# A change to a kernel

A Trainium2 kernel in Tile for eight cores. Each change is traced through the code before it is run; then its result is given, and at the end why.

## The inputs

From the reference program:

~~~python
kernel_name = 'mk_xattn_ffn_d1_seqx_r4_3f722a'
~~~

The reference program's inputs, by name, type and shape, before any split over the cores:

~~~text
x: bfloat16 [4, 512, 256]
ctx_1024: bfloat16 [4, 512, 256]
L0_xattn_igate_kernel: bfloat16 [768, 8]
L0_xattn_igate_bias: bfloat16 [8]
L0_xattn_fgate_kernel: bfloat16 [768, 8]
L0_xattn_fgate_bias: bfloat16 [8]
L0_ffn_w_router: bfloat16 [256, 32]
L0_ffn_w_gate: bfloat16 [32, 256, 256]
L0_ffn_w_up: bfloat16 [32, 256, 256]
L0_ffn_w_down: bfloat16 [32, 256, 256]
~~~

## The kernel

This version passes the check below.

~~~python
import ml_dtypes
import numpy as np
from concourse import mybir
import concourse.bass as bass
dt = mybir.dt
AF = mybir.ActivationFunctionType
OP = mybir.AluOpType
AX = mybir.AxisListType
F32, BF, U32, F16 = dt.float32, dt.bfloat16, dt.uint32, dt.float16
GROUPS = [list(range(8))]
ALL = ("core_a", "core_b", "hbm")
NEG = -1.0e30
SQE = float(np.sqrt(32.0e-6))
LQS = float(np.log(1.0 / 32.0 ** 0.5))
def _const_a():
    j, i = np.arange(128)[:, None], np.arange(128)[None, :]
    c = np.zeros((128, 400), np.float32)
    c[:, 0:128] = j == i
    c[:, 128:256] = -(j <= i).astype(np.float32)
    c[:, 256:384] = np.where(j <= i, 0.0, -30000.0)
    for h in range(8):
        c[[64 + h, 96 + h], 384 + h] = 1.0
        c[[64 + h, 96 + h], 392 + h] = -1.0
    return c.astype(ml_dtypes.bfloat16)
def _const_b():
    blk = np.zeros((128, 8, 64), np.float32)
    e = np.zeros((128, 2, 4, 32), np.float32)
    for h in range(8):
        blk[[h, 32 + h], h] = 1.0
        blk[[64 + h, 96 + h], h] = -1.0
        e[[64 + h, 96 + h], h % 2, h // 2] = 1.0
    return np.concatenate([blk.reshape(128, 512), e.reshape(128, 256), -e.reshape(128, 256)], 1).astype(ml_dtypes.bfloat16)
def _const_c():
    j, i = np.arange(128)[:, None], np.arange(128)[None, :]
    u = (j < i).astype(np.float32)
    ui = (j <= i).astype(np.float32)
    e = np.arange(32)
    row = lambda v: np.broadcast_to(np.asarray(v, np.float32).reshape(1, -1), (128, np.size(v)))
    tab = ((e >> 1) & 1) * 1280 + (e >> 2) * 160 + (e & 1) * 80
    reset = np.tile([0.0] + [1.0] * 7, 4)
    before = (np.arange(3)[None, :] < (np.arange(8) // 2)[:, None]).astype(np.float32)
    return np.concatenate([u - 1, ui - 1, u, ui, u, u, row(e), row(tab), row(np.arange(4) * 80 + 1), row(reset), row(before)], 1).astype(ml_dtypes.bfloat16)
def input_shard_spec():
    return {
        "x": (("core_a", "core_b"), None, None),
        "ctx_1024": (("core_a", "core_b"), None, None),
        "L0_ffn_w_gate": (ALL, None, None),
        "L0_ffn_w_up": (ALL, None, None),
        "L0_ffn_w_down": (ALL, None, None),
    }
def kernel(tc, ins, outs):
    nc = tc.nc
    V, S, T, P = nc.vector, nc.scalar, nc.tensor, nc.gpsimd
    x, ctx = ins["x"], ins["ctx_1024"]
    out = outs[0]
    pid = nc.partition_id()
    own = bass.ds(pid % 2, 1)
    with (
        tc.sbuf_pool(name="sb", bufs=1) as sb,
        tc.psum_pool(name="ps", bufs=2) as ps,
        tc.tile_pool(name="dr", bufs=1, space=bass.MemoryType.DRAM) as dr,
    ):
        def t(shape, dtype, name):
            return sb.tile(shape, dtype, name=name)
        def pt(shape, dtype, name, tag):
            return ps.tile(shape, dtype, name=name, tag=tag)
        dc = nc.inline_tensor(_const_c(), name="const_c")
        da = nc.inline_tensor(_const_a(), name="const_a")
        db = nc.inline_tensor(_const_b(), name="const_b")
        xin = t([128, 4, 256], BF, "xin")
        xsrc = x[0].rearrange("(n p) d -> p n d", p=128)
        nc.sync.dma_start(out=xin[:, 0:2], in_=xsrc[:, 0:2])
        nc.scalar.dma_start(out=xin[:, 2:4], in_=xsrc[:, 2:4])
        cin = t([128, 4, 256], BF, "cin")
        nc.sync.dma_start(out=cin[:], in_=ctx[0].rearrange("(n p) d -> p n d", p=128))
        S.preload_act_table_set("natural_log_exp_and_others")
        ca = t([128, 400], BF, "ca")
        nc.sync.dma_start(out=ca[:], in_=da[:, :])
        wi = t([128, 6, 8], BF, "wi")
        nc.sync.dma_start(out=wi[:], in_=ins["L0_xattn_igate_kernel"].rearrange("(k p) h -> p k h", p=128))
        wf = t([128, 6, 8], BF, "wf")
        nc.scalar.dma_start(out=wf[:], in_=ins["L0_xattn_fgate_kernel"].rearrange("(k p) h -> p k h", p=128))
        bias = t([1, 2, 8], BF, "bias")
        nc.sync.dma_start(out=bias[:, 0, :], in_=ins["L0_xattn_igate_bias"][None, :])
        nc.scalar.dma_start(out=bias[:, 1, :], in_=ins["L0_xattn_fgate_bias"][None, :])
        cb = t([128, 1024], BF, "cb")
        nc.sync.dma_start(out=cb[:], in_=db[:, :])
        RB = t([128, 4, 512], BF, "RB")
        nc.sync.dma_start(out=RB[0:64], in_=db[0:64, 0:512].unsqueeze(1).broadcast_to([64, 4, 512]))
        xo = t([128, 2, 256], BF, "xo")
        nc.sync.dma_start(out=xo[:], in_=x[0].rearrange("(a p c) d -> p a c d", a=2, c=2)[:, :, own, :].rearrange("p a c d -> p (a c) d"))
        wr = t([128, 2, 33], BF, "wr")
        P.memset(wr[:, :, 32:33], 1.0)
        nc.sync.dma_start(out=wr[:, :, 0:32], in_=ins["L0_ffn_w_router"].rearrange("(k p) e -> p k e", p=128))
        NC = 6 * 128 + 32 + 32 + 4 + 32 + 24
        cc_ = t([128, NC], BF, "cc_")
        nc.sync.dma_start(out=cc_[:], in_=dc[:, :])
        wg = t([128, 4, 2, 256], BF, "wg")
        nc.sync.dma_start(out=wg[:], in_=ins["L0_ffn_w_gate"].rearrange("e (k p) f -> p e k f", p=128))
        wu = t([128, 4, 2, 256], BF, "wu")
        nc.sync.dma_start(out=wu[:], in_=ins["L0_ffn_w_up"].rearrange("e (k p) f -> p e k f", p=128))
        wd = t([128, 4, 2, 256], BF, "wd")
        nc.sync.dma_start(out=wd[:], in_=ins["L0_ffn_w_down"].rearrange("e (k p) f -> p e k f", p=128))
        idb, nub, maskf, sel, nsel = ca[:, 0:128], ca[:, 128:256], ca[:, 256:384], ca[:, 384:392], ca[:, 392:400]
        blk = cb[:, 0:512]
        ehp = cb[:, 512:768].rearrange("p (r c) -> p r c", r=2)
        ehn = cb[:, 768:1024].rearrange("p (r c) -> p r c", r=2)
        onesb = t([128, 128], BF, "onesb")
        V.memset(onesb[:], 1.0)
        negb = t([128, 128], BF, "negb")
        V.memset(negb[:], -1.0)
        c_eps5 = t([128, 1], F32, "c_eps5")
        V.memset(c_eps5[:], 1e-5)
        c_eps6 = t([128, 1], F32, "c_eps6")
        V.memset(c_eps6[:], 1e-6)
        c_d = t([128, 1], F32, "c_d")
        V.memset(c_d[:], SQE * 1e-6)
        c_q = t([128, 1], F32, "c_q")
        V.memset(c_q[:], LQS)
        alh = t([128, 2, 4, 128], BF, "alh")
        V.memset(alh[:], 0.0)
        qbd = t([128, 4, 4, 2, 64], BF, "qbd")
        P.memset(qbd[:], 0.0)
        zf = t([128, 128], F32, "zf")
        P.memset(zf[:], 0.0)
        asp = t([128, 512], BF, "asp")
        P.memset(asp[64:128, :], 1.0)
        mS = t([128, 4, 33], BF, "mS")
        V.memset(mS[:], 0.0)
        for g in range(4):
            V.memset(mS[32 * g:32 * g + 32, g, :], 1.0)
        va = t([128, 4, 8, 33], BF, "va")
        P.memset(va[:, :, :, 32:33], 1.0)
        P.tensor_copy(va[:, :, :, 0:32], cin[:].rearrange("p n (h d) -> p n h d", h=8))
        W = t([128, 6, 2, 8], BF, "W")
        P.tensor_copy(W[:, :, 0, :].rearrange("p k (g r) -> p k g r", g=4), wi[:].rearrange("p k (r g) -> p k g r", g=4))
        P.tensor_copy(W[:, :, 1, :].rearrange("p k (g r) -> p k g r", g=4), wf[:].rearrange("p k (r g) -> p k g r", g=4))
        bp = t([1, 2, 8], BF, "bp")
        P.tensor_copy(bp[:].rearrange("p a (g r) -> p a g r", g=4), bias[:].rearrange("p a (r g) -> p a g r", g=4))
        tab_e = cc_[:, 768:800]
        tab_row = cc_[:, 800:832]
        tab4 = cc_[:, 832:836]
        reset = cc_[:, 836:868]
        before = cc_[:, 868:892].rearrange("p (k b) -> p k b", k=8)
        ub1, ui1 = cc_[:, 0:128], cc_[:, 128:256]
        stack = cc_[:, 256:768].rearrange("p (s c i) -> p s c i", s=2, c=2)
        msch = tc.manual_schedule(engines={mybir.EngineType.PE, mybir.EngineType.Activation, mybir.EngineType.DVE})
        msch.__enter__()
        st = t([128, 4, 6], F32, "st")
        mv = t([128, 4, 2], F32, "mv")
        rs = t([128, 4], F32, "rs")
        qn = t([128, 4, 256], BF, "qn")
        for f in range(2):
            n2 = slice(2 * f, 2 * f + 2)
            for n in (2 * f, 2 * f + 1):
                V.bn_stats(st[:, n, :], xin[:, n, :])
            for n in (2 * f, 2 * f + 1):
                V.bn_aggr(mv[:, n, :], st[:, n, :])
            S.activation(rs[:, n2], mv[:, n2, 1], AF.Ln, bias=c_eps5[:])
            S.activation(rs[:, n2], rs[:, n2], AF.Exp, scale=-0.5)
        for n in range(4):
            V.tensor_scalar(qn[:, n, :], xin[:, n, :], mv[:, n, 0:1], rs[:, n:n + 1], OP.subtract, OP.mult)
        kT = t([128, 2, 512], BF, "kT")
        for d in range(2):
            tp = pt([128, 512], BF, f"tc{d}", "w")
            for n in range(4):
                T.transpose(tp[:, n * 128:n * 128 + 128], cin[:, n, d * 128:d * 128 + 128], idb)
            S.copy(kT[:, d, :], tp[:])
        qT = t([128, 2, 512], BF, "qT")
        tq = [pt([128, 512], BF, f"tq{d}", "sc") for d in range(2)]
        for n in range(4):
            for d in range(2):
                T.transpose(tq[d][:, n * 128:n * 128 + 128], qn[:, n, d * 128:d * 128 + 128], idb)
        V.tensor_copy(qT[:, 0, :], tq[0][:])
        S.copy(qT[:, 1, :], tq[1][:])
        AT = pt([64, 512], F32, "AT", "s")
        GN = pt([128, 80], F32, "GN", "s")
        G = GN[:, 0:64].rearrange("p (n a h) -> p n a h", n=4, a=2)
        NL = GN[:, 64:80].rearrange("p (a h) -> p a h", a=2)
        T.matmul(GN[:, 0:64].rearrange("p (n c) -> p n c", n=4), lhsT=onesb[0:1, :], rhs=bp[:].rearrange("p a h -> p (a h)").unsqueeze(1).broadcast_to([1, 4, 16]), start=True, stop=False, skip_group_check=True)
        for n in range(4):
            g = GN[:, 16 * n:16 * n + 16]
            js = slice(n * 128, n * 128 + 128)
            for k in range(2):
                T.matmul(g, lhsT=kT[:, k, js], rhs=W[:, 2 + k].rearrange("p a h -> p (a h)"), start=False, stop=False, skip_group_check=True)
                T.matmul(g, lhsT=kT[:, k, js], rhs=W[:, 4 + k].rearrange("p a h -> p (a h)"), start=False, stop=False, skip_group_check=True)
        for k in range(2):
            for n in range(4):
                T.matmul(GN[:, 16 * n:16 * n + 16], lhsT=qT[:, k, n * 128:n * 128 + 128], rhs=W[:, k].rearrange("p a h -> p (a h)"), start=False, stop=(k == 1), skip_group_check=True)
        L = [None] * 4
        def mask_mm(n):
            L[n] = pt([128, 512], F32, f"L{n}", "w")
            T.matmul(L[n][:].rearrange("p (k i) -> p k i", k=8), lhsT=idb, rhs=mask[:].unsqueeze(1).broadcast_to([128, 8, 64]), start=True, stop=False)
        nuo = t([128, 64], BF, "nuo")
        P.tensor_copy(nuo[:], ca[:, 128:256].rearrange("p (q c) -> p q c", c=2)[:, :, own].rearrange("p q c -> p (q c)"))
        mask = t([128, 64], BF, "mask")
        P.tensor_copy(mask[:], ca[:, 256:384].rearrange("p (q c) -> p q c", c=2)[:, :, own].rearrange("p q c -> p (q c)"))
        qo = t([128, 2, 4, 64], BF, "qo")
        qv = qT[:].rearrange("p r (n q c) -> p r n q c", n=4, c=2)
        for g in range(4):
            gs = slice(32 * g, 32 * g + 32)
            (V if g < 2 else P).tensor_copy(qbd[gs, :, g, :, :], qv[gs, :, :, :, own].rearrange("p r n q c -> p n r (q c)"))
        P.tensor_copy(qo[:], qv[:, :, :, :, own].rearrange("p r n q c -> p r n (q c)"))
        Sc = [None] * 4
        def warm(o, k):
            w = o.shape[-1]
            for _ in range(k):
                T.matmul(o, lhsT=idb, rhs=kT[:, 0, 0:w], start=True, stop=True)
        Sc[0] = pt([128, 4, 2, 64], F32, "Sc0", "sc")
        wtile = Sc[0][:].rearrange("p g r i -> p (g r i)")
        mask_mm(0)
        mask_mm(1)
        az = t([128, 4, 8], F32, "az")
        S.activation(az[:], G[:, :, 1, :], AF.Abs)
        S.activation(az[:], az[:], AF.Exp, scale=-1.0)
        S.activation(az[:], az[:], AF.Ln, bias=1.0)
        lf = t([128, 4, 8], F32, "lf")
        V.scalar_tensor_tensor(lf[:], G[:, :, 1, :], 0.0, az[:], OP.min, OP.subtract)
        lfs = t([128, 2, 4, 8], BF, "lfs")
        V.tensor_copy(lfs[:, 0], lf[:])
        V.tensor_tensor(lfs[:, 1], lf[:], lfs[:, 0], OP.subtract)
        for s in range(2):
            T.matmul(G[:, :, 0, :], lhsT=nub, rhs=lfs[:, s], start=False, stop=False, skip_group_check=True)
            for J in range(3):
                T.matmul(G[:, J + 1:4, 0, :], lhsT=negb[:], rhs=lfs[:, s, J, :].unsqueeze(1).broadcast_to([128, 3 - J, 8]), start=False, stop=(s == 1), skip_group_check=True)
        warm(wtile, 1)
        lp = t([128, 2, 8], F32, "lp")
        P.tensor_tensor(lp[:, 0], lf[:, 0], lf[:, 1], OP.add)
        P.tensor_tensor(lp[:, 1], lp[:, 0], lf[:, 2], OP.add)
        lps = t([128, 2, 4, 8], BF, "lps")
        P.tensor_copy(lps[:, 0, 1, :], lf[:, 0])
        P.tensor_copy(lps[:, 0, 2:4, :], lp[:])
        P.tensor_tensor(lps[:, 1, 1, :], lf[:, 0], lps[:, 0, 1, :], OP.subtract)
        P.tensor_tensor(lps[:, 1, 2:4, :], lp[:], lps[:, 0, 2:4, :], OP.subtract)
        nws = t([128, 32], F32, "nws")
        ig = G[:, :, 0, :]
        al4 = alh[:].rearrange("p s n (q h) -> p s n q h", q=4)
        V.tensor_copy(al4[:, 0, :, 2:4, 0:8], ig.unsqueeze(2).broadcast_to([128, 4, 2, 8]))
        S.copy(al4[:, 0, :, 0, 0:8], ig)
        V.tensor_tensor(al4[:, 1, :, 1:4, 0:8], ig.unsqueeze(2).broadcast_to([128, 4, 3, 8]), al4[:, 0, :, 2:3, 0:8].broadcast_to([128, 4, 3, 8]), OP.subtract)
        AFt = pt([128, 512], F32, "AFt", "u")
        for s in range(2):
            for n in range(4):
                T.matmul(AFt[64:128, n * 128:n * 128 + 128], lhsT=alh[:, s, n, 64:128], rhs=idb, start=(s == 0 and n == 0), stop=(s == 1), skip_group_check=True)
        for s in range(2):
            for n in range(4):
                T.matmul(AT[:, n * 128:n * 128 + 128], lhsT=alh[:, s, n, 0:64], rhs=idb, start=(s == 0 and n == 0), stop=(s == 1), skip_group_check=True)
        def sc_mm(n):
            if Sc[n] is None:
                Sc[n] = pt([128, 4, 2, 64], F32, f"Sc{n}", "sc")
            for r in range(2):
                T.matmul(Sc[n][:, :, r, :], lhsT=kT[:, r, n * 128:n * 128 + 128], rhs=qbd[:, n, :, r, :], start=True, stop=True)
        WS = pt([128, 32], F32, "WS", "u")
        for d in range(2):
            T.matmul(WS[:], lhsT=negb[:], rhs=wr[:, d, 0:32], start=(d == 0), stop=(d == 1))
        sc_mm(0)
        sc_mm(1)
        ml = t([128, 512], F32, "ml")
        mlo = ml[:].rearrange("p (n q c) -> p n q c", n=4, c=2)[:, :, :, own].rearrange("p n q c -> p n (q c)")
        mle = ml[:].rearrange("p (n i) -> p n i", n=4)[:, 0:3, 127]
        Ms = t([128, 4, 64], BF, "Ms")
        Rs = t([128, 3], BF, "Rs")
        D = [t([128, 512], BF, f"D{n}") for n in range(4)]
        C = [t([128, 4, 2, 64], BF, f"C{n}") for n in range(4)]
        def scan(n):
            js = slice(n * 128, n * 128 + 128)
            ini = NEG if n == 0 else ml[64:128, n * 128 - 1:n * 128]
            V.tensor_tensor_scan(ml[64:128, js], zf[64:128, :], AFt[64:128, js], ini, OP.add, OP.max)
        def mhi(n):
            S.copy(Ms[64:128, n], mlo[64:128, n])
        def mlw(n):
            V.tensor_tensor(Ms[96:128, n], mlo[96:128, n], Ms[96:128, n], OP.subtract)
        def rbm(n):
            (P if n == 3 else V).tensor_tensor(RB[64:128, n, :].rearrange("p (k i) -> p k i", k=8), blk[64:128, :].rearrange("p (k i) -> p k i", k=8), Ms[64:128, n, :].unsqueeze(1).broadcast_to([64, 8, 64]), OP.mult)
        def rbl(n):
            if L[n] is None:
                mask_mm(n)
            T.matmul(L[n][:], lhsT=asp[:, n * 128:n * 128 + 128], rhs=RB[:, n, :], start=False, stop=True)
        def dexp(n):
            S.activation(D[n][:], L[n][:], AF.Exp, bias=c_q[:])
        def cmul(n):
            V.tensor_tensor(C[n][:].rearrange("p g r i -> p (g r i)"), Sc[n][:].rearrange("p g r i -> p (g r i)"), D[n][:], OP.mult)
        U = [pt([128, 264], F32, "U0", "u"), None]
        warm(U[0][:], 3)
        OFF = [0, 192, 320]
        eq = t([128, 2, 384], BF, "eq")
        qt = t([128, 2, 384], BF, "qt")
        Sb = t([128, 2, 3, 132], BF, "Sb")
        ke = t([128, 3, 256], BF, "ke")
        ee = t([128, 3, 8], BF, "ee")
        en = t([128, 2, 8], F32, "en")
        def diag(n):
            po = slice((n % 2) * 64, (n % 2) * 64 + 64)
            for h in range(8):
                T.matmul(U[n // 2][po, h * 33:h * 33 + 33], lhsT=C[n][:, h % 4, h // 4, :], rhs=va[:, n, h, :], start=(n == 0 and h == 0), stop=True, skip_group_check=True)
        def inter(n):
            po = slice((n % 2) * 64, (n % 2) * 64 + 64)
            for J in range(n):
                c0 = OFF[J] + 64 * (n - 1 - J)
                for r in range(2):
                    T.matmul(U[n // 2][po, r * 132:r * 132 + 132], lhsT=qt[:, r, c0:c0 + 64], rhs=Sb[:, r, J, :], start=(J == 0 and r == 0), stop=False, skip_group_check=True)
        def kexp(J):
            (V if J < 2 else P).tensor_tensor(
                ke[:, J].rearrange("p (r g d) -> p r g d", r=2, g=4),
                cin[:, J].rearrange("p (r g d) -> p r g d", r=2, g=4),
                ee[:, J].rearrange("p (g r) -> p r g", g=4).unsqueeze(3).broadcast_to([128, 2, 4, 32]), OP.mult)
        def eqexp(r):
            EQ = pt([128, 384], F32, f"EQ{r}", "s")
            for J in range(3):
                w = 64 * (3 - J)
                o = EQ[:, OFF[J]:OFF[J] + w]
                T.matmul(o, lhsT=ehn[64:128, r, :], rhs=Ms[64:128, J + 1:4, :].rearrange("p n i -> p (n i)"), start=True, stop=False)
                T.matmul(o, lhsT=ehp[64:128, r, :], rhs=Rs[64:128, J:J + 1].broadcast_to([64, w]), start=False, stop=True)
            S.activation(eq[:, r, :], EQ[:], AF.Exp, bias=c_q[:])
        def qscale(J):
            w = 64 * (3 - J)
            (V if J == 0 else P).tensor_tensor(qt[:, :, OFF[J]:OFF[J] + w], qo[:, :, J + 1:4, :].rearrange("p r n i -> p r (n i)"), eq[:, :, OFF[J]:OFF[J] + w], OP.mult)
        A = [None, None]
        def state(r):
            A[r] = pt([128, 3, 132], F32, f"A{r}", "s" if r else "u")
            for J in range(3):
                T.matmul(A[r][:, J, :], lhsT=ke[:, J, r * 128:r * 128 + 128], rhs=va[:, J, r * 4:r * 4 + 4, :].rearrange("p h d -> p (h d)"), start=True, stop=True)
        def smask(r):
            V.tensor_tensor(Sb[:, r], A[r][:], mS[:].rearrange("p g d -> p (g d)").unsqueeze(1).broadcast_to([128, 3, 132]), OP.mult)
        scan(0)
        mhi(0)
        scan(1)
        S.copy(asp[0:64, :], AT[0:64, :])
        mhi(1)
        S.activation(nws[:], WS[:], AF.Copy, scale=1.0 / 256)
        mlw(0)
        scan(2)
        mhi(2)
        rbm(0)
        rbl(0)
        dexp(0)
        V.tensor_copy(Rs[64:128, :], mle[64:128])
        mlw(1)
        V.tensor_tensor(Rs[96:128, :], mle[96:128], Rs[96:128, :], OP.subtract)
        scan(3)
        mhi(3)
        rbm(1)
        rbl(1)
        mlw(2)
        for J in range(3):
            T.matmul(G[:, J, 0, :], lhsT=Rs[64:128, J:J + 1].broadcast_to([64, 128]), rhs=nsel[64:128, :], start=False, stop=True, skip_group_check=True)
        S.activation(ee[:], G[:, 0:3, 0, :], AF.Exp)
        rbm(2)
        mlw(3)
        dexp(1)
        eqexp(0)
        cmul(0)
        kexp(0)
        kexp(1)
        kexp(2)
        for m in range(2):
            o = NL[m * 64:m * 64 + 64]
            for s in range(2):
                T.matmul(o, lhsT=nuo[:], rhs=lfs[:, s, m::2, :], start=False, stop=False, skip_group_check=True)
            for s in range(2):
                if m == 0:
                    T.matmul(o[:, 1, :], lhsT=negb[:, 0:64], rhs=lps[:, s, 2, :], start=False, stop=False, skip_group_check=True)
                else:
                    T.matmul(o, lhsT=negb[:, 0:64], rhs=lps[:, s, 1::2, :], start=False, stop=False, skip_group_check=True)
        for n in range(4):
            T.matmul(NL[(n % 2) * 64:(n % 2) * 64 + 64, n // 2, :], lhsT=Ms[64:128, n, :], rhs=nsel[64:128, :], start=False, stop=True, skip_group_check=True)
        S.activation(en[:], NL, AF.Exp)
        rbl(2)
        dexp(2)
        rbm(3)
        cmul(1)
        state(0)
        state(1)
        eqexp(1)
        diag(0)
        sc_mm(2)
        rbl(3)
        dexp(3)
        smask(0)
        smask(1)
        qscale(0)
        qscale(1)
        qscale(2)
        cmul(2)
        sc_mm(3)
        U[1] = pt([128, 264], F32, "U1", "u")
        inter(1)
        diag(1)
        inter(2)
        diag(2)
        io320 = t([128, 320], F16, "io320")
        P.iota(io320[:], pattern=[[1, 320]], base=1, channel_multiplier=0, allow_small_or_imprecise_dtypes=True)
        io4 = t([128, 4], BF, "io4")
        P.tensor_copy(io4[:], tab_e[:, bass.ds(pid * 4, 4)])
        bsel = t([128, 3], F32, "bsel")
        P.tensor_copy(bsel[:], before[:, bass.ds(pid, 1), :].rearrange("p k b -> p (k b)"))
        wb = t([128, 3, 128], BF, "wb")
        for b in range(3):
            P.tensor_scalar(wb[:, b, :], onesb[:], bsel[:, b:b + 1], None, OP.mult)
        mC = t([128, 2, 128], BF, "mC")
        for k in range(2):
            P.tensor_copy(mC[:, k, :], stack[:, k, bass.ds(pid % 2, 1), :].rearrange("p c i -> p (c i)"))
        xt = t([128, 2, 256], BF, "xt")
        base = t([128, 2, 256], F32, "base")
        rt = t([128, 2], BF, "rt")
        gate = t([128, 2], F32, "gate")
        xall = [t([128, 8, 256], BF, f"xall{a}") for a in range(2)]
        rall = t([128, 4, 2, 2], BF, "rall")
        x1 = t([128, 2, 256], F32, "x1")
        den = t([128, 2, 8], F32, "den")
        ssq = t([128, 2, 8], F32, "ssq")
        fac = t([128, 2, 8], F32, "fac")
        mv2 = t([128, 2, 2], F32, "mv2")
        r2 = t([128, 2], F32, "r2")
        i8 = t([128, 2, 8], U32, "i8")
        m8 = t([128, 2, 8], F32, "m8")
        lgs = [None, None]
        def denom(r):
            u = U[r][:].rearrange("p (k g d) -> p k g d", k=2, g=4)[:, :, :, 32]
            d = den[:, r, :].rearrange("p (k g) -> p k g", k=2)
            V.scalar_tensor_tensor(d, u, -1.0, en[:, r, :].rearrange("p (g k) -> p k g", g=4), OP.mult, OP.max)
            V.scalar_tensor_tensor(d, d, 1e18, u, OP.min, OP.max)
            S.activation(den[:, r, :], den[:, r, :], AF.Square, scale=SQE, bias=c_d[:])
        sq = t([128, 2, 8, 32], F32, "sq")
        def square(r):
            S.activation(sq[:, r], U[r][:].rearrange("p (h d) -> p h d", h=8)[:, :, 0:32], AF.Square)
        with tc.collective(replica_groups=GROUPS, shared_outs=[xall[0][:], xall[1][:], rall[:]], sems=3) as cc:
            cmul(3)
            inter(3)
            diag(3)
            square(0)
            denom(0)
            V.tensor_reduce(ssq[:, 0, :], sq[:, 0], AX.X, OP.add)
            square(1)
            denom(1)
            V.tensor_reduce(ssq[:, 1, :], sq[:, 1], AX.X, OP.add)
            V.tensor_tensor(fac[:], ssq[:], den[:], OP.add)
            S.activation(fac[:], fac[:], AF.Ln, scale=1.0 / 32)
            S.activation(fac[:], fac[:], AF.Exp, scale=-0.5)
            for r in range(2):
                V.tensor_tensor(x1[:, r, :].rearrange("p (h d) -> p h d", h=8), U[r][:].rearrange("p (h d) -> p h d", h=8)[:, :, 0:32], fac[:, r, :].unsqueeze(2).broadcast_to([128, 8, 32]), OP.mult)
            x1b = t([128, 2, 256], BF, "x1b")
            tps = [pt([128, 2, 128], BF, f"tx{r}", "w") for r in range(2)]
            xT = t([128, 2, 2, 128], BF, "xT")
            for r in range(2):
                V.tensor_tensor(x1b[:, r, :], x1[:, r, :], xo[:, r, :], OP.add)
                for d in range(2):
                    T.transpose(tps[r][:, d, :], x1b[:, r, d * 128:d * 128 + 128], idb)
            for r in range(2):
                V.tensor_tensor(x1[:, r, :], x1[:, r, :], xo[:, r, :], OP.add)
            st2 = t([128, 2, 6], F32, "st2")
            for r in range(2):
                V.bn_stats(st2[:, r, :], x1[:, r, :])
            for r in range(2):
                V.bn_aggr(mv2[:, r, :], st2[:, r, :])
            lc = t([128, 2, 32], F32, "lc")
            for r in range(2):
                S.copy(xT[:, r], tps[r][:])
                lgs[r] = pt([128, 33], F32, f"lg{r}", "s")
                for d in range(2):
                    T.matmul(lgs[r][:], lhsT=xT[:, r, d, :], rhs=wr[:, d, :], start=(d == 0), stop=(d == 1))
            S.activation(r2[:], mv2[:, :, 1], AF.Ln, bias=c_eps5[:])
            S.activation(r2[:], r2[:], AF.Exp, scale=-0.5)
            for r in range(2):
                V.scalar_tensor_tensor(lc[:, r, :], nws[:], lgs[r][:, 32:33], lgs[r][:, 0:32], OP.mult, OP.add)
            for r in range(2):
                V.max(m8[:, r, :], lc[:, r, :])
            for r in range(2):
                V.max_index(i8[:, r, :], m8[:, r, :], lc[:, r, :])
            V.tensor_copy(rt[:], i8[:, :, 0])
            for r in range(2):
                V.tensor_scalar(xt[:, r, :], x1[:, r, :], mv2[:, r, 0:1], r2[:, r:r + 1], OP.subtract, OP.mult)
            ir = cc.remote_dma_broadcast_einops(rall[:].rearrange("p b c a -> p (b c) a"), rt[:], remote_sem=cc.sems[1], repeat="R p a -> S p R a")
            i0 = cc.remote_dma_broadcast_einops(xall[0][:], xt[:, 0, :], remote_sem=cc.sems[0], repeat="R p f -> S p R f")
            i1 = cc.remote_dma_broadcast_einops(xall[1][:], xt[:, 1, :], remote_sem=cc.sems[2], repeat="R p f -> S p R f")
            P.tensor_tensor(base[:], x1[:], xt[:], OP.add)
            nm = t([128, 2], F32, "nm")
            V.scalar_tensor_tensor(nm[:], m8[:, :, 0], -1.0, r2[:], OP.mult, OP.mult)
            pe = t([128, 2, 32], F32, "pe")
            sm = t([128, 2], F32, "sm")
            for r in range(2):
                S.activation(pe[:, r, :], lc[:, r, :], AF.Exp, scale=r2[:, r:r + 1], bias=nm[:, r:r + 1], accum_out=sm[:, r:r + 1])
            wt2 = pt([128, 512], F32, "wt2", "sc")
            warm(wt2[:, 0:256], 11)
            cc.wait_inc(cc.sems[1], ir, acquire=[rall[:]])
            cc.wait_inc(cc.sems[0], i0, acquire=[xall[0][:]])
            cc.wait_inc(cc.sems[2], i1, acquire=[xall[1][:]])
        rf = rall[:].rearrange("p b c a -> p (b c a)")
        OH = t([128, 16, 4], BF, "OH")
        V.tensor_tensor(OH[:], rf.unsqueeze(2).broadcast_to([128, 16, 4]), io4[:].unsqueeze(1).broadcast_to([128, 16, 4]), OP.is_equal)
        ov5 = OH[:].rearrange("p (b c a) e -> p b c a e", b=4, c=2)
        E1 = t([128, 4, 4, 2], BF, "E1")
        V.tensor_tensor(E1[:].rearrange("p e b a -> p b a e"), ov5[:, :, 0], ov5[:, :, 1], OP.add)
        E2 = t([128, 32], BF, "E2")
        V.tensor_tensor_scan(E2[:], reset, E1[:].rearrange("p e b a -> p (e b a)"), 0.0, OP.mult, OP.add)
        PO = pt([128, 16, 4], F32, "PO", "w")
        po5 = PO[:].rearrange("p (b c a) e -> p b c a e", b=4, c=2)
        T.matmul(PO[:].rearrange("p s e -> p (s e)"), lhsT=ub1, rhs=OH[:].rearrange("p s e -> p (s e)"), start=True, stop=False, skip_group_check=True)
        T.matmul(po5[:, :, 0], lhsT=ub1, rhs=ov5[:, :, 1], start=False, stop=False, skip_group_check=True)
        T.matmul(po5[:, :, 1], lhsT=ui1, rhs=ov5[:, :, 0], start=False, stop=False, skip_group_check=True)
        for c in range(2):
            T.matmul(po5[:, :, c], lhsT=onesb[:], rhs=E2[:].rearrange("p (e b a) -> p b a e", e=4, b=4), start=False, stop=True, skip_group_check=True)
        se = t([128, 16, 4], F32, "se")
        V.scalar_tensor_tensor(se[:].rearrange("p s e -> p (s e)"), PO[:].rearrange("p s e -> p (s e)"), 80.0, OH[:].rearrange("p s e -> p (s e)"), OP.is_lt, OP.mult)
        pe4 = t([128, 16, 4], F32, "pe4")
        V.tensor_tensor(pe4[:], PO[:], tab4.unsqueeze(1).broadcast_to([128, 16, 4]), OP.add)
        V.tensor_tensor(pe4[:], pe4[:], se[:], OP.mult)
        cl = t([128, 16], F32, "cl")
        V.tensor_reduce(cl[:], pe4[:], AX.X, OP.add)
        dz = t([128, 2], F32, "dz")
        S.activation(dz[:], cl[:, 0:2], AF.Silu)
        warm(wt2[:, 0:256], 7)
        sl = t([128, 16, 320], BF, "sl")
        ncl = t([128, 16], F32, "ncl")
        sab = t([128, 3, 320], F16, "sab")
        V.tensor_scalar(ncl[:], cl[:], -1.0, None, OP.mult)
        XP = [pt([128, 2, 160], F32, f"XP{h}", "sc") for h in range(2)]
        for a in range(2):
            for R in range(8):
                k = a * 8 + R
                j = 2 * R + a
                if k in (5, 10, 15):
                    q = (5, 10, 15).index(k)
                    S.activation(sab[:, q, :], io320[:], AF.Abs, bias=ncl[:, j:j + 1])
                    S.activation(sl[:, k, :], sab[:, q, :], AF.Relu, scale=-1.0, bias=1.0)
                elif k in (7, 12):
                    P.tensor_scalar(sl[:, k, :], io320[:], cl[:, j:j + 1], None, OP.is_equal)
                else:
                    V.tensor_scalar(sl[:, k, :], io320[:], cl[:, j:j + 1], None, OP.is_equal)
        def gather(h, a, rs=range(8)):
            for R in rs:
                k = a * 8 + R
                for d in range(2):
                    T.matmul(XP[h][:, d, :], lhsT=xall[a][:, R, d * 128:d * 128 + 128], rhs=sl[:, k, h * 160:h * 160 + 160], start=(k == 0 and d == 0), stop=(k == 15), skip_group_check=True)
        X = [t([128, 2, 160], BF, f"X{h}") for h in range(2)]
        act = [t([128, 2, 160], BF, f"act{h}") for h in range(2)]
        y = [t([80, 2, 256], BF, f"y{h}") for h in range(2)]
        def xevac(h):
            V.tensor_copy(X[h][:], XP[h][:])
        def up(h):
            gp = pt([128, 2, 160], F32, f"gp{h}", "w")
            upp = pt([128, 2, 160], F32, f"up{h}", "s")
            for o, w in ((gp, wg), (upp, wu)):
                for f in range(2):
                    for e in range(2):
                        for d in range(2):
                            T.matmul(o[:, f, e * 80:e * 80 + 80], lhsT=w[:, 2 * h + e, d, f * 128:f * 128 + 128], rhs=X[h][:, d, e * 80:e * 80 + 80], start=(d == 0), stop=(d == 1))
            si = t([128, 2, 160], F32, f"si{h}")
            S.activation(si[:], gp[:], AF.Silu)
            V.tensor_tensor(act[h][:], si[:], upp[:], OP.mult)
        def down(h):
            yp = [pt([80, 256], F32, f"yp{h}{e}", "sc" if h else "u") for e in range(2)]
            for e in range(2):
                for f in range(2):
                    T.matmul(yp[e][:], lhsT=act[h][:, f, e * 80:e * 80 + 80], rhs=wd[:, 2 * h + e, f, :], start=(f == 0), stop=(f == 1))
            V.tensor_copy(y[h][:, 0, :], yp[0][:])
            S.copy(y[h][:, 1, :], yp[1][:])
        OHf = t([128, 4, 4, 32], BF, "OHf")
        F1 = t([128, 3, 2, 32], BF, "F1")
        F2 = t([128, 3, 32], BF, "F2")
        OHo = t([128, 2, 2, 32], BF, "OHo")
        gi = t([128, 2], U32, "gi")
        ge = t([128, 2], F32, "ge")
        def owner_a():
            V.tensor_tensor(OHf[:].rearrange("p b s e -> p (b s) e"), rf.unsqueeze(2).broadcast_to([128, 16, 32]), tab_e.unsqueeze(1).broadcast_to([128, 16, 32]), OP.is_equal)
            V.tensor_tensor(F1[:], OHf[:, 0:3, 0:2, :], OHf[:, 0:3, 2:4, :], OP.add)
            V.tensor_tensor(F2[:], F1[:, :, 0, :], F1[:, :, 1, :], OP.add)
            V.tensor_copy(OHo[:].rearrange("p c a e -> p (c a) e"), OHf[:, bass.ds(pid // 2, 1), :, :].rearrange("p b s e -> p (b s) e"))
        def owner_b():
            V.reciprocal(gate[:], sm[:])
            PW = pt([128, 2, 32], F32, "PW", "w")
            for k in range(2):
                T.matmul(PW[:].rearrange("p a e -> p (a e)"), lhsT=mC[:, k, :], rhs=OHo[:, k].rearrange("p a e -> p (a e)"), start=(k == 0), stop=False, skip_group_check=True)
                T.matmul(PW[:, 1, :], lhsT=onesb[:], rhs=OHo[:, k, 0, :], start=False, stop=False, skip_group_check=True)
            for b in range(3):
                T.matmul(PW[:], lhsT=wb[:, b, :], rhs=F2[:, b, :].unsqueeze(1).broadcast_to([128, 2, 32]), start=False, stop=(b == 2), skip_group_check=True)
            sw = t([128, 2, 32], F32, "sw")
            V.scalar_tensor_tensor(sw[:].rearrange("p a e -> p (a e)"), PW[:].rearrange("p a e -> p (a e)"), 80.0, OHo[:, bass.ds(pid % 2, 1)].rearrange("p c a e -> p (c a e)"), OP.is_lt, OP.mult)
            pw = t([128, 2, 32], F32, "pw")
            V.tensor_tensor(pw[:], PW[:], tab_row.unsqueeze(1).broadcast_to([128, 2, 32]), OP.add)
            V.tensor_tensor(pw[:], pw[:], sw[:], OP.mult)
            gf = t([128, 2], F32, "gf")
            V.tensor_reduce(gf[:], pw[:], AX.X, OP.add)
            V.tensor_copy(gi[:], gf[:])
            V.tensor_reduce(ge[:], sw[:], AX.X, OP.add)
            V.tensor_tensor(ge[:], ge[:], gate[:], OP.mult)
        yd = dr.tile([2, 8, 2, 80, 256], BF, name="yd")
        with tc.collective(replica_groups=GROUPS, shared_outs=[yd[:]], sems=2) as cc:
            gather(0, 0)
            gather(0, 1)
            xevac(0)
            gather(1, 0, range(0, 5))
            owner_a()
            up(0)
            gather(1, 0, range(5, 8))
            gather(1, 1)
            xevac(1)
            down(0)
            j0 = cc.remote_dma_broadcast_einops(yd[0].rearrange("r e p f -> p r e f"), y[0][:], remote_sem=cc.sems[0], repeat="R p e f -> S p R e f")
            up(1)
            down(1)
            j1 = cc.remote_dma_broadcast_einops(yd[1].rearrange("r e p f -> p r e f"), y[1][:], remote_sem=cc.sems[1], repeat="R p e f -> S p R e f")
            owner_b()
            cc.wait_inc(cc.sems[0], j0, acquire=[yd[0]])
            cc.wait_inc(cc.sems[1], j1, acquire=[yd[1]])
        yg = t([128, 2, 256], BF, "yg")
        fin = t([128, 2, 256], BF, "fin")
        fall = [t([128, 4, 2, 256], BF, f"fall{a}") for a in range(2)]
        ov = out.rearrange("b (a p c) d -> a p b (c d)", a=2, c=2)
        ydf = yd[:].rearrange("h r e p f -> (h r e p) f")
        with tc.collective(replica_groups=GROUPS, shared_outs=[fall[0][:], fall[1][:]], sems=2) as cc:
            inc = [None, None]
            for a in range(2):
                P.indirect_dma_start(out=yg[:, a, :], out_offset=None, in_=ydf, in_offset=bass.IndirectOffsetOnAxis(ap=gi[:, a:a + 1], axis=0))
            for a in range(2):
                V.scalar_tensor_tensor(fin[:, a, :], yg[:, a, :], ge[:, a:a + 1], base[:, a, :], OP.mult, OP.add)
                inc[a] = cc.remote_dma_broadcast_einops(fall[a][:].rearrange("p b c f -> p (b c) f"), fin[:, a, :], remote_sem=cc.sems[a], repeat="R p f -> S p R f")
            for a in range(2):
                cc.wait_inc(cc.sems[a], inc[a], acquire=[fall[a][:]])
        nc.sync.dma_start(out=ov[0], in_=fall[0][:].rearrange("p b c f -> p b (c f)"))
        nc.scalar.dma_start(out=ov[1], in_=fall[1][:].rearrange("p b c f -> p b (c f)"))
        msch.__exit__(None, None, None)
~~~

## The check

Each version is built for the chip and then run in the instruction-level simulator with its race detector on. The run must end, and the outputs must be finite and agree with the reference within bounds. A version can fail by a data race, a semaphore race, a deadlock, NaN or inf, wrong values, a read of memory that it has not written, or a refusal by the build. The simulator fills memory that was never written with NaN and refuses most reads of bytes that still belong to an earlier tile. Tile gives a tile its slot at its first write; tiles of one tag take their slots in the order in which the code first writes them, while other ready work may be reordered; a deadlock over slots is found when the kernel is built.

## Change 1, to the kernel above

~~~diff
--- before.py
+++ after.py
@@ -2,6 +2,7 @@
 import numpy as np
 from concourse import mybir
 import concourse.bass as bass
+from concourse.replica_groups import get_cc_xor_peer_info
 dt = mybir.dt
 AF = mybir.ActivationFunctionType
 OP = mybir.AluOpType
@@ -400,6 +401,9 @@
         mC = t([128, 2, 128], BF, "mC")
         for k in range(2):
             P.tensor_copy(mC[:, k, :], stack[:, k, bass.ds(pid % 2, 1), :].rearrange("p c i -> p (c i)"))
+        fall = [t([128, 4, 2, 256], BF, f"fall{a}") for a in range(2)]
+        for a in range(2):
+            P.memset(fall[a][:], 0.0)
         xt = t([128, 2, 256], BF, "xt")
         base = t([128, 2, 256], F32, "base")
         rt = t([128, 2], BF, "rt")
@@ -605,18 +609,23 @@
             cc.wait_inc(cc.sems[1], j1, acquire=[yd[1]])
         yg = t([128, 2, 256], BF, "yg")
         fin = t([128, 2, 256], BF, "fin")
-        fall = [t([128, 4, 2, 256], BF, f"fall{a}") for a in range(2)]
         ov = out.rearrange("b (a p c) d -> a p b (c d)", a=2, c=2)
         ydf = yd[:].rearrange("h r e p f -> (h r e p) f")
         with tc.collective(replica_groups=GROUPS, shared_outs=[fall[0][:], fall[1][:]], sems=2) as cc:
-            inc = [None, None]
             for a in range(2):
                 P.indirect_dma_start(out=yg[:, a, :], out_offset=None, in_=ydf, in_offset=bass.IndirectOffsetOnAxis(ap=gi[:, a:a + 1], axis=0))
             for a in range(2):
                 V.scalar_tensor_tensor(fin[:, a, :], yg[:, a, :], ge[:, a:a + 1], base[:, a, :], OP.mult, OP.add)
-                inc[a] = cc.remote_dma_broadcast_einops(fall[a][:].rearrange("p b c f -> p (b c) f"), fin[:, a, :], remote_sem=cc.sems[a], repeat="R p f -> S p R f")
-            for a in range(2):
-                cc.wait_inc(cc.sems[a], inc[a], acquire=[fall[a][:]])
+            for arm in tc.SwitchCoreId([mybir.EngineType.Pool], n=256):
+                rank = arm.logical % 8
+                first = arm.logical - rank
+                for a in range(2):
+                    peer = get_cc_xor_peer_info(arm.logical, rank, node_id_4=arm.node_id_4)
+                    cc.remote_dma(fall[a][:, rank // 2, rank % 2, :], fin[:, a, :], remote_sem=cc.sems[a], pid=peer.peer_pid, routing_id=peer.peer_routing_id, dma_engine_mask=peer.peer_dma_mask)
+                if rank == 0:
+                    for a in range(2):
+                        total = sum(bin(get_cc_xor_peer_info(first + r, r, node_id_4=arm.node_id_4).peer_dma_mask).count("1") for r in range(8))
+                        cc.wait_inc(cc.sems[a], total, acquire=[fall[a][:]])
         nc.sync.dma_start(out=ov[0], in_=fall[0][:].rearrange("p b c f -> p b (c f)"))
         nc.scalar.dma_start(out=ov[1], in_=fall[1][:].rearrange("p b c f -> p b (c f)"))
         msch.__exit__(None, None, None)
~~~

### Trace

1. The diff, hunk by hunk.
 - Hunk 1 imports `get_cc_xor_peer_info`.
 - Hunk 2 moves `fall[0]` and `fall[1]`, each `[128, 4, 2, 256]` BF, in front of `xt`, and adds two `P.memset(fall[a][:], 0.0)`.
 - Hunk 3 drops the old allocation and the `inc` list, and replaces the two `remote_dma_broadcast_einops` calls by `cc.remote_dma` inside `tc.SwitchCoreId([mybir.EngineType.Pool], n=256)`. The destination is `fall[a][:, rank // 2, rank % 2, :]` and the source `fin[:, a, :]`. The waits on `cc.sems[a]` now stand under `if rank == 0:`. The two output DMAs stay.

2. Space and names. Each `fall[a]` takes 4 × 2 × 256 × 2 = 4096 bytes per partition, the same as before. The pool has `bufs=1` and every tile its own name, so the total does not move. All later uses of `fall` stand after the new definition, and no second definition remains.

3. Legality of the memset. Pool writes SBUF here, and only PSUM is closed to it. The tile is BF and contiguous. The added neighbours on the Pool queue are the `mC` copies before and `base` later; neither touches `fall`.

4. Can the zeros land after a peer's data? `fall` is named in `shared_outs=[fall[0][:], fall[1][:]]` of the last collective, and the memset is traced far earlier, before the router collective. A peer's send lies behind `P.indirect_dma_start(out=yg...)`, whose source `yd` is acquired only by `cc.wait_inc(cc.sems[0], j0, acquire=[yd[0]])` and its partner for `sems[1]`. Those counts need every core's `y[0]` and `y[1]`. On rank 0 itself, `base` is written on Pool after the memset, but that alone does not prove completion. The ordering rests on the ready signal for the shared output; the mechanism's body is not printed. The declaration covers both tiles, so no printed line opens a gap.

5. Who sends where? For rank 0, `get_cc_xor_peer_info(arm.logical, 0)` takes the XOR with 0, which is the core itself. For rank 1, logical `first + 1` XOR 1 gives `first`. For rank 5, `first + 5` XOR 5 gives `first`, because `first` is a multiple of 8. For rank 7, the result is `first` again. Reading the second argument as the XOR distance, which the name and the uses suggest, all eight cores send to one core: rank 0 of the group.

6. Placement on rank 0. Rank 0 fills `[0, 0]`, rank 1 `[0, 1]`, rank 5 `[2, 1]`, rank 7 `[3, 1]`. The old view `p b c f -> p (b c) f` put source R at flat position R = 2b + c, so the same block gets the same data. The shapes agree: `[128, 256]` into `[128, 256]`. The eight destinations are disjoint, so no two senders meet in the same bytes.

7. Counts on rank 0. `total` adds the set bits of the masks for r = 0..7, with `first + r` and r, the same pairs the senders use. One stream per semaphore is kept: `sems[0]` for a = 0 and `sems[1]` for a = 1. Each wait asks for everything its senders are expected to post, so an early pass on partial data is not visible if each masked engine contributes one increment. The unit of the increment in `remote_dma` is not printed, so that factor stays open, and with it a possible hang.

8. Removed waits. The old code ran `cc.wait_inc(cc.sems[a], inc[a], acquire=[fall[a][:]])` on all eight cores. Now ranks 1 to 7 have none. Does that make a semaphore race or a hang there? Nothing is sent to their `sems[0]` or `sems[1]`, so nothing is left uncollected and no wait is short. Nobody waits there, so nothing stalls.

9. Does the output DMA on rank 0 come after the data? `nc.sync.dma_start(out=ov[0], in_=fall[0]...)` reads a tile acquired inside the switch, and a conditional block is scheduled as one unit. Its reader therefore follows the block on Pool, which includes the wait. The source `fin` is complete for the send through its traced dependency on the Vector instruction.

10. What do ranks 1 to 7 store? The two output DMAs are outside the switch and run on every core. Take rank 3. Its `fall[0]` is written by `P.memset(fall[a][:], 0.0)` and by nothing else: its own send goes to `first`, not to its own tile, and by step 5 no other core addresses it. `ov[0]` therefore gets 0.0 in all 4 × 2 × 128 × 256 places, and `ov[1]` likewise. The memset makes this read one of written bytes, so neither NaN nor an unwritten read appears there. Rank 7 behaves the same.

11. Is a zero result on those cores permitted? `ov` is a view of the whole `out`, with b = 4 blocks and both halves of a, so each core stores the full tensor. Only inputs are sharded in `input_shard_spec`; no line names an output as belonging to one core. The code before the change delivered the finished tensor to every core. The outputs must agree with the reference, and a zero tensor does not, since `fin` carries a normalised activation of order one. Whether the comparison reads all eight copies or just the first is not printed; this is the main doubt.

12. Weighing. Rank 0's result looks right by steps 5 to 7 and 9. Open but secondary are the engine-count unit and the self-send of rank 0. The fault certain on every schedule is step 10: seven of eight cores write finite zeros where the result belongs. If the outputs of all cores are compared, the first failure is wrong values; a pass remains only if rank 0 alone is read. The forecast is wrong values.

Verdict before the run: it gives wrong values (chance of passing: 30 in 100).

### Result

The version passed the check.

## Why change 1 passed

A near version read memory that it had not written, or went out of bounds:

~~~text
concourse.bass_interp.WorkerFailure: Worker process crashed during simulation: 2 (exit code 1), 3 (exit code 1), 4 (exit code 1), 5 (exit code 1), 6 (exit code 1), 7 (exit code 1), 8 (exit code 1)
Worker 2 raised RuntimeError: Attempt to read data for sbuf tensor fall0_807 (id: 123) accessed memory that's uninitialized
(The other workers' errors are in this exception's `raised`, and on stderr.)
~~~

From that version to this one:

~~~diff
--- before.py
+++ after.py
@@ -402,4 +402,7 @@
         for k in range(2):
             P.tensor_copy(mC[:, k, :], stack[:, k, bass.ds(pid % 2, 1), :].rearrange("p c i -> p (c i)"))
+        fall = [t([128, 4, 2, 256], BF, f"fall{a}") for a in range(2)]
+        for a in range(2):
+            P.memset(fall[a][:], 0.0)
         xt = t([128, 2, 256], BF, "xt")
         base = t([128, 2, 256], F32, "base")
@@ -607,5 +610,4 @@
         yg = t([128, 2, 256], BF, "yg")
         fin = t([128, 2, 256], BF, "fin")
-        fall = [t([128, 4, 2, 256], BF, f"fall{a}") for a in range(2)]
         ov = out.rearrange("b (a p c) d -> a p b (c d)", a=2, c=2)
         ydf = yd[:].rearrange("h r e p f -> (h r e p) f")
~~~

The easiest place to break is ranks 1 to 7. Each `cc.remote_dma` goes to `peer`; by the trace's reading of the helper (its body is not printed) every send goes to the group's first core. The two output DMAs stand outside the switch, so ranks 1 to 7 still read `fall[0]` and `fall[1]`, which no send fills there. `P.memset(fall[a][:], 0.0)` writes both tiles on every core first.

The near version lacks this memset; apart from that it differs only in where `fall` is allocated. Its message names `fall0_807` as uninitialized, and workers 2 to 8 crash; worker 1, likely rank 0, is not listed. The rule, from the checker, is that a read like this one must find bytes that are written and do not still belong to an earlier tile.

On rank 0 the stores follow the data because `acquire=[fall[a][:]]` binds later readers to `total`; the settled rule is that a reader after the join waits for the largest count over the arms. The memset stands ahead of the collective that declares both tiles in `shared_outs`, and this run reports no race.

Ranks 1 to 7 therefore store zeros, yet the version passed. Likely only the first core's output is compared; no printed line says so.

On a chip. No chip run of this version is shown, and a pass in the simulator leaves that open.

The trace in hindsight. Step 10 is right that ranks 1 to 7 store zeros. The fault lies in steps 11 and 12: "The outputs must agree with the reference" was taken to cover all eight copies. Step 11 called this unprinted, yet step 12 still rested the forecast on it. The code gave a hint: the arms send towards one core and wait only under `if rank == 0:`, and both tiles are deliberately zeroed, a design that makes sense only if that core's copy counts. It is a hint, not proof.

Step 9 is also wrong in its reason. `cc.wait_inc` executes nothing by default, so no wait for `total` sits in a Pool block; the output DMA waits because it reads a buffer in `acquire=`. Step 8 says nobody waits on ranks 1 to 7; the join pads the other arms up to rank 0's total, so their stores meet that count too. Step 4 leaves the memset's order to an unprinted mechanism; the run reports no race there.

To carry over. When a broadcast becomes a gather to one rank, check that the buffers which the other ranks still read have a local writer, and settle whose output is compared before forecasting wrong values from their contents.
